# A change to a kernel

A Trainium2 kernel in Tile for eight cores. Each change is traced through the code before it is run; then its result is given, and at the end why.

## The inputs

From the reference program:

~~~python
kernel_name = 'mk_sandwich_d1_jaxref_r8_2fe901'
~~~

The reference program's inputs, by name, type and shape, before any split over the cores:

~~~text
L0_attn_x: bfloat16 [1, 2048, 128]
L0_attn_Wq: bfloat16 [128, 128]
L0_attn_Wk: bfloat16 [128, 128]
L0_attn_Wv: bfloat16 [128, 128]
L0_attn_gq: bfloat16 [8]
L0_attn_gk: bfloat16 [8]
L0_attn_Wo: bfloat16 [128, 128]
L0_attn_bo: bfloat16 [128]
L0_attn_ln_w: bfloat16 [128]
L0_attn_ln_b: bfloat16 [128]
L0_ffn_ln_gamma: bfloat16 [128]
L0_ffn_ln_beta: bfloat16 [128]
L0_ffn_router_w: bfloat16 [128, 8]
L0_ffn_gate_up_w: bfloat16 [8, 128, 1024]
L0_ffn_down_w: bfloat16 [8, 512, 128]
L0_ffn_shared_gate_up_w: bfloat16 [128, 256]
L0_ffn_shared_down_w: bfloat16 [128, 128]
~~~

## The kernel

This version passes the check below.

~~~python
import math
import numpy as np
import concourse.bass as bass
import concourse.tile as tile
from concourse import mybir
F32 = mybir.dt.float32
BF16 = mybir.dt.bfloat16
F16 = mybir.dt.float16
ACT = mybir.ActivationFunctionType
ALU = mybir.AluOpType
AX = mybir.AxisListType
NCORES = 8
D = 128
H = 16
HD = 8
TOK = 256
NT = TOK // 128
THRESH = 0.29514
SHARP = 15.0
EPS = 1e-5
E = 8
F = 512
FC = F // 128
SIG10 = 1.0 / (1.0 + math.exp(-10.0))
SIGM10 = 1.0 / (1.0 + math.exp(10.0))
ALL = [list(range(NCORES))]
GROUPS = [(0, 0), (0, 64), (1, 0), (1, 64)]
M = 64
HPM = 128 // M
def input_shard_spec():
    return {"L0_attn_x": (None, ("core_a", "core_b", "hbm"), None)}
def kernel(tc, ins, outs):
    nc = tc.nc
    out = outs[0]
    pid = nc.vector.partition_id()
    NG = len(GROUPS)
    eye = np.eye(128, dtype=np.float16)
    hm = np.zeros((128, H, 32), np.float16)
    for p in range(128):
        hm[p, p // HD, :] = 1.0
    rep = np.zeros((128, 128), np.float16)
    for p in range(128):
        rep[p % HD, p] = 1.0
    iot = np.tile(np.arange(E, dtype=np.float16), (128, 1))
    cen = (np.eye(128) - 1.0 / 128.0).astype(np.float16)
    eye_d = nc.inline_tensor(eye, name="eye_table")
    c16_d = nc.inline_tensor(np.concatenate([rep, hm.reshape(128, -1), iot, cen], axis=1), name="c16_table")
    pos = np.zeros((128, HPM), np.float32)
    for p in range(128):
        pos[p, (p // HD) % HPM] = 1.0
    c32 = np.concatenate([pos, np.full((128, 1), math.sqrt(EPS * D)), np.eye(128)[:, :2], np.ones((128, M))], axis=1).astype(np.float32)
    c32_d = nc.inline_tensor(c32, name="c32_table")
    with (
        tc.sbuf_pool(name="const", bufs=1) as cst,
        tc.sbuf_pool(name="work", bufs=2) as wk,
        tc.sbuf_pool(name="sig", bufs=7) as sgp,
        tc.psum_pool(name="ps_s", bufs=3) as ps_s,
        tc.psum_pool(name="ps_m", bufs=1) as ps_m,
        tc.sbuf_pool(name="gath", bufs=1) as gp,
        tc.manual_schedule(engines={mybir.EngineType.PE, mybir.EngineType.Activation, mybir.EngineType.DVE, mybir.EngineType.Pool}),
    ):
        x_sb = cst.tile([128, NT, D], BF16, name="x_sb")
        nc.sync.dma_start(out=x_sb[:], in_=ins["L0_attn_x"][0].rearrange("(n p) d -> p n d", p=128))
        ident = cst.tile([128, 128], F16, name="ident")
        nc.scalar.dma_start(out=ident[:], in_=eye_d[:])
        wall = cst.tile([128, 3, D], BF16, name="wall")
        nc.sync.dma_start(out=wall[:, 1, :], in_=ins["L0_attn_Wk"][:, :])
        nc.scalar.dma_start(out=wall[:, 0, :], in_=ins["L0_attn_Wq"][:, :])
        lnwb = cst.tile([128, 2], BF16, name="lnwb")
        nc.sync.dma_start(out=lnwb[:, 0:1], in_=ins["L0_attn_ln_w"][:].rearrange("(p o) -> p o", o=1))
        nc.sync.dma_start(out=lnwb[:, 1:2], in_=ins["L0_attn_ln_b"][:].rearrange("(p o) -> p o", o=1))
        consts = cst.tile([128, 256 + H * 32 + E], F16, name="consts")
        nc.sync.dma_start(out=consts[:], in_=c16_d[:])
        nc.sync.dma_start(out=wall[:, 2, :], in_=ins["L0_attn_Wv"][:, :])
        rep_t = consts[0:HD, 0:128]
        hmask = consts[:, 128 : 128 + H * 32].rearrange("p (h q) -> p h q", h=H)
        iota = consts[:, 128 + H * 32 : 128 + H * 32 + E]
        cen_t = consts[:, 128 + H * 32 + E :]
        g8 = cst.tile([HD, 2], BF16, name="g8")
        nc.gpsimd.dma_start(out=g8[:, 0:1], in_=ins["L0_attn_gq"][:].rearrange("(p o) -> p o", o=1))
        nc.gpsimd.dma_start(out=g8[:, 1:2], in_=ins["L0_attn_gk"][:].rearrange("(p o) -> p o", o=1))
        mhalf = cst.tile([128, 1], F32, name="mhalf")
        nc.gpsimd.memset(mhalf[:], -0.5)
        ones = cst.tile([128, 512], F16, name="ones")
        nc.vector.memset(ones[:], 1.0)
        mine = gp.tile([128, 2 * TOK], F16, name="mine")
        every = gp.tile([128, NCORES, 2 * TOK], F16, name="every")
        fin = gp.tile([128, NT, D], BF16, name="fin")
        evs = [gp.tile([M, NCORES, D], BF16, name=f"ev{g}") for g, (n, p0) in enumerate(GROUPS)]
        ccm = tc.collective(replica_groups=ALL, shared_outs=[every[:]] + [e[:] for e in evs], sems=1 + NG)
        cc = ccm.__enter__()
        warm = wk.tile([128, 1], F32, name="warm")
        nc.scalar.activation(out=warm[:], in_=ones[:, 0:1], func=ACT.Sqrt)
        idle_ps = ps_m.tile([128, 512], F32, name="idle_ps", tag="acc")
        def keep_warm(k, ps=None):
            for _ in range(k):
                nc.tensor.matmul(idle_ps[:] if ps is None else ps, lhsT=ones[:, 0:128], rhs=ones[:], start=True, stop=True, skip_group_check=True)
        keep_warm(7)
        st = wk.tile([128, NT, 6], F32, name="st")
        mv = cst.tile([128, NT, 2], F32, name="mv")
        xch = wk.tile([128, NT, D], F16, name="xch")
        for n in range(NT):
            nc.vector.bn_stats(out=st[:, n, :], in_=x_sb[:, n, :])
        for n in range(NT):
            nc.vector.bn_aggr(out=mv[:, n, :], in_=st[:, n, :])
        va = wk.tile([128, 2, NT], F32, name="va")
        nc.vector.tensor_scalar(out=va[:, 1, :], in0=mv[:, :, 1], scalar1=1.0 + EPS, scalar2=EPS * EPS, op0=ALU.mult, op1=ALU.add)
        nc.vector.tensor_scalar(out=va[:, 0, :], in0=mv[:, :, 1], scalar1=EPS, scalar2=None, op0=ALU.add)
        sd = wk.tile([128, 2, NT], F32, name="sd")
        nc.scalar.activation(out=sd[:], in_=va[:], func=ACT.Sqrt)
        rs = cst.tile([128, 2, NT], F32, name="rs")
        nc.vector.reciprocal(out=rs[:], in_=sd[:])
        for n in range(NT):
            nc.vector.tensor_scalar(out=xch[:, n, :], in0=x_sb[:, n, :], scalar1=mv[:, n, 0:1], scalar2=rs[:, 1, n : n + 1], op0=ALU.subtract, op1=ALU.mult)
        rv = wk.tile([128, NT], F32, name="rv")
        nc.vector.tensor_tensor(out=rv[:], in0=rs[:, 0, :], in1=sd[:, 1, :], op=ALU.mult)
        xT_ps = ps_s.tile([128, NT, 128], F16, name="xT_ps", tag="s")
        xT = wk.tile([128, NT, 128], F16, name="xT")
        xTs = wk.tile([128, NT, 128], F16, name="xTs")
        for n in range(NT):
            nc.tensor.transpose(xT_ps[:, n, :], xch[:, n, :], ident[:])
        keep_warm(1)
        for n in range(NT):
            nc.vector.tensor_scalar(out=xTs[:, n, :], in0=xT_ps[:, n, :], scalar1=lnwb[:, 0:1], scalar2=lnwb[:, 1:2], op0=ALU.mult, op1=ALU.add)
        nc.scalar.copy(out=xT[:], in_=xT_ps[:])
        qk_ps = ps_s.tile([128, NT, 512], F32, name="qk_ps", tag="s")
        for n in range(NT):
            nc.tensor.matmul(qk_ps[:, n, 0 : 2 * D], lhsT=xTs[:, n, :], rhs=wall[:, 0:2, :], start=True, stop=True)
        vg_ps = ps_s.tile([128, 2, 512], F32, name="vg_ps", tag="s")
        for n in range(NT):
            nc.tensor.matmul(vg_ps[:, 0, n * D : (n + 1) * D], lhsT=xT[:, n, :], rhs=wall[:, 2, :], start=True, stop=True)
        nc.tensor.matmul(vg_ps[:, 0, NT * D : NT * D + 2], lhsT=rep_t, rhs=g8[:], start=True, stop=True)
        gcol = cst.tile([128, 2], F32, name="gcol")
        keep_warm(4)
        qT = cst.tile([128, TOK], F16, name="qT")
        sq = wk.tile([128, NT, 2 * H, HD], F32, name="sq")
        ss = wk.tile([128, NT, 2 * H], F32, name="ss")
        nrm = wk.tile([128, NT, 2 * H], F32, name="nrm")
        rn = wk.tile([128, NT, 2 * H], F32, name="rn")
        qkh = wk.tile([128, NT, 2 * H, HD], F16, name="qkh")
        dummy = wk.tile([128, 1], F32, name="dummy")
        qmg = [cst.tile([128, H, M], F16, name=f"qm{g}") for g, (n, p0) in enumerate(GROUPS)]
        def make_qm(g, h0, h1):
            n, p0 = GROUPS[g]
            m = M
            a = m // 32
            nc.vector.tensor_tensor(
                out=qmg[g][:, h0:h1, :].rearrange("p h (a q) -> p h a q", q=32),
                in0=qT[:, n * 128 + p0 : n * 128 + p0 + m].rearrange("p (o a q) -> p o a q", o=1, q=32).to_broadcast([128, h1 - h0, a, 32]),
                in1=hmask[:, h0:h1, :].unsqueeze(2).to_broadcast([128, h1 - h0, a, 32]),
                op=ALU.mult,
            )
        v_sb = wk.tile([128, NT, D], F32, name="v_sb")
        bd = cst.tile([128, 2, H, HD], F16, name="bd")
        def l2_scale(n):
            nc.vector.scalar_tensor_tensor(
                out=qkh[:, n],
                in0=rn[:, n, :].unsqueeze(2).to_broadcast([128, 2 * H, HD]),
                scalar=1e12,
                in1=qk_ps[:, n, 0 : 2 * D].rearrange("p (h d) -> p h d", d=HD),
                op0=ALU.min,
                op1=ALU.mult,
            )
        def l2_transpose(n):
            qkT_ps = ps_m.tile([128, 2, 128], F16, name="qkT_ps", tag="m")
            for t in (0, 1):
                nc.tensor.transpose(qkT_ps[:, t, :], qkh[:, n, t * H : (t + 1) * H, :].rearrange("p h d -> p (h d)"), ident[:])
            return qkT_ps
        def l2_copy(n, qkT_ps):
            nc.vector.tensor_copy(out=qT[:, n * 128 : (n + 1) * 128], in_=qkT_ps[:, 0, :])
            nc.vector.tensor_copy(out=mine[:, n * 128 : (n + 1) * 128], in_=qkT_ps[:, 1, :])
        for n in range(NT):
            nc.scalar.activation(out=sq[:, n].rearrange("p a b -> p (a b)"), in_=qk_ps[:, n, 0 : 2 * D], func=ACT.Square)
            nc.vector.tensor_reduce(out=ss[:, n, :], in_=sq[:, n], axis=AX.X, op=ALU.add)
        nc.scalar.copy(out=gcol[:], in_=vg_ps[:, 0, NT * D : NT * D + 2])
        for n in range(NT):
            nc.scalar.activation(out=nrm[:, n, :], in_=ss[:, n, :], func=ACT.Sqrt)
        nc.scalar.activation(out=dummy[:], in_=nrm[:, NT - 1, 0:1], func=ACT.Sigmoid)
        nc.vector.reciprocal(out=rn[:, 0, :], in_=nrm[:, 0, :])
        l2_scale(0)
        t0_ps = l2_transpose(0)
        keep_warm(2)
        nc.vector.reciprocal(out=rn[:, 1, :], in_=nrm[:, 1, :])
        l2_copy(0, t0_ps)
        make_qm(0, 0, 8)
        make_qm(0, 8, 16)
        l2_scale(1)
        make_qm(1, 0, 8)
        for n in range(NT):
            nc.scalar.activation(out=v_sb[:, n, :], in_=vg_ps[:, 0, n * D : (n + 1) * D], func=ACT.Copy, scale=rv[:, n : n + 1])
        for t in (1, 0):
            nc.gpsimd.tensor_scalar(out=bd[:, t], in0=hmask[:, :, 0:HD], scalar1=gcol[:, t : t + 1], scalar2=None, op0=ALU.mult)
        flags = {"started": False}
        accs = {}
        kv = [mine] + [None] * (NCORES - 1)
        def unit_list(g, js):
            m = M
            kts = [(j, n) for j in js for n in range(NT)]
            cols = [(j, n, c) for j, n in kts for c in range(0, H * m, 512)]
            return [(g, cols[i : i + 2]) for i in range(0, len(cols), 2)]
        def emit_s(u, split=False):
            g, cols = u
            ps = ps_s.tile([128, 2, 512], F32, name="s_ps", tag="s")
            q = qmg[g][:].rearrange("p h q -> p (h q)")
            for k, (j, n, c) in enumerate(cols):
                r = slice(64 * k, 64 * k + 64) if split else slice(0, 128)
                nc.tensor.matmul(ps[:, k, :], lhsT=kv[j][r, n * 128 : (n + 1) * 128], rhs=q[r, c : c + 512], start=True, stop=True)
            return ps
        def emit_sig(ps):
            sg = sgp.tile([128, 2, 512], F16, name="sg")
            nc.scalar.activation(out=sg[:], in_=ps[:], func=ACT.Sigmoid, bias=-SHARP * THRESH, scale=SHARP)
            return sg
        def emit_av(u, sg):
            g, cols = u
            m = M
            w = HD * (128 // m)
            acc = accs["acc"]
            for k, (j, n, c) in enumerate(cols):
                for b in range(4):
                    i = c // 128 + b
                    nc.tensor.matmul(
                        acc[:, g, i * w : (i + 1) * w],
                        lhsT=sg[:, k, b * 128 : (b + 1) * 128],
                        rhs=kv[j][:, TOK + n * 128 + i * w : TOK + n * 128 + (i + 1) * w],
                        start=not flags["started"],
                        stop=True,
                        skip_group_check=True,
                    )
                    flags["started"] = True
        EARLY = 4
        sched = []
        for g in range(EARLY):
            sched += [(u, False) for u in unit_list(g, [0])]
        NEARLY = len(sched)
        for g in range(NG):
            us = unit_list(g, range(0 if g >= EARLY else 1, NCORES))
            sched += [(u, i == len(us) - 1) for i, u in enumerate(us)]
        ahead, pend = [], []
        def push_sig():
            u, ps, last = ahead.pop(0)
            pend.append((u, emit_sig(ps), last))
        def push_s(i, split=False, lead=2):
            u, last = sched[i]
            ahead.append((u, emit_s(u, split), last))
            if len(ahead) > lead:
                push_sig()
        push_s(0, lead=0)
        t1_ps = l2_transpose(1)
        l2_copy(1, t1_ps)
        push_s(1, lead=0)
        make_qm(1, 8, 16)
        for n in range(NT):
            nc.tensor.matmul(vg_ps[:, 1, n * D : (n + 1) * D], lhsT=mine[:, n * 128 : (n + 1) * 128], rhs=bd[:, 1].rearrange("p h d -> p (h d)"), start=True, stop=True)
        nc.vector.tensor_tensor(out=mine[:, TOK:], in0=vg_ps[:, 1, 0 : NT * D], in1=v_sb[:].rearrange("p n d -> p (n d)"), op=ALU.mult)
        inc = cc.remote_dma_broadcast_einops(every[:], mine[:], remote_sem=cc.sems[0], repeat="R p f -> S p R f")
        cc.wait_inc(cc.sems[0], inc, acquire=[every[:]])
        accs["acc"] = ps_m.tile([128, NG, D], F32, name="acc", tag="acc")
        make_qm(2, 0, H)
        make_qm(3, 0, H)
        for i in range(2, NEARLY):
            push_s(i)
            if len(pend) > 1:
                pu, psg, pl = pend.pop(0)
                emit_av(pu, psg)
        last_copy = None
        for j in range(1, NCORES):
            t = cst.tile([128, 2 * TOK], F16, name=f"kv{j}")
            last_copy = nc.vector.tensor_copy(out=t[:], in_=every[:, bass.ds((pid + j) % NCORES, 1), :].rearrange("p o f -> p (o f)"))
            kv[j] = t
        def later(d):
            tc.add_manual_dep(d.ins, last_copy.ins.name, mybir.DependencyInfo(mybir.DependencyClass.Sync, mybir.DependencyReason.DATA), reason="after the gather")
        def load(shape, src, name, dt=BF16):
            t = cst.tile(shape, dt, name=name)
            later(nc.sync.dma_start(out=t[:], in_=src))
            return t
        wo = load([128, D], ins["L0_attn_Wo"][:, :], "wo")
        c32_t = load([128, HPM + 3 + M], c32_d[:], "c32", F32)
        bob = load([128, D], ins["L0_attn_bo"][:].partition_broadcast(128), "bob")
        gbb = cst.tile([128, 2], BF16, name="gbb")
        later(nc.sync.dma_start(out=gbb[:, 0:1], in_=ins["L0_ffn_ln_gamma"][:].rearrange("(p o) -> p o", o=1)))
        later(nc.sync.dma_start(out=gbb[:, 1:2], in_=ins["L0_ffn_ln_beta"][:].rearrange("(p o) -> p o", o=1)))
        rw = load([128, E], ins["L0_ffn_router_w"][:, :], "rw")
        sgu = load([128, 256], ins["L0_ffn_shared_gate_up_w"][:, :], "sgu")
        sdn = load([128, D], ins["L0_ffn_shared_down_w"][:, :], "sdn")
        guw = cst.tile([128, E, 2 * F], BF16, name="guw")
        dnw = cst.tile([128, E, FC, D], BF16, name="dnw")
        for e in range(E):
            later(nc.sync.dma_start(out=guw[:, e, :], in_=ins["L0_ffn_gate_up_w"][e]))
            later(nc.sync.dma_start(out=dnw[:, e, :, :], in_=ins["L0_ffn_down_w"][e].rearrange("(c p) d -> p c d", p=128)))
        gMg = []
        xc = cst.tile([128, NT, D], F32, name="xc")
        var1 = cst.tile([128, NT], F32, name="var1")
        boc = cst.tile([128, D + 1], F32, name="boc")
        woc = cst.tile([128, D], F16, name="woc")
        bo16 = cst.tile([2, D + 1], F16, name="bo16")
        def setup():
            yield
            for n in range(NT):
                nc.vector.tensor_scalar(out=xc[:, n, :], in0=x_sb[:, n, :], scalar1=mv[:, n, 0:1], scalar2=None, op0=ALU.subtract)
            nc.vector.tensor_scalar(out=var1[:], in0=mv[:, :, 1], scalar1=1.0 + EPS, scalar2=1.0 + EPS + EPS * EPS, op0=ALU.mult, op1=ALU.add)
            for _ in range(6):
                yield
            wom = wk.tile([128, 2], F32, name="wom")
            nc.vector.tensor_reduce(out=wom[:, 0:1], in_=wo[:], axis=AX.X, op=ALU.add)
            nc.vector.tensor_reduce(out=wom[:, 1:2], in_=bob[:], axis=AX.X, op=ALU.add)
            nc.vector.tensor_scalar(out=wom[:], in0=wom[:], scalar1=1.0 / D, scalar2=None, op0=ALU.mult)
            nc.vector.tensor_scalar(out=woc[:], in0=wo[:], scalar1=wom[:, 0:1], scalar2=None, op0=ALU.subtract)
            nc.vector.tensor_scalar(out=boc[:, 0:D], in0=bob[:], scalar1=wom[:, 1:2], scalar2=None, op0=ALU.subtract)
            nc.vector.tensor_copy(out=boc[:, D:], in_=c32_t[:, HPM : HPM + 1])
            nc.vector.tensor_copy(out=bo16[:], in_=boc[0:2])
            bo32 = wk.tile([2, D + 1], F32, name="bo32")
            nc.vector.tensor_tensor(out=bo32[:], in0=boc[0:2], in1=bo16[:], op=ALU.subtract)
            nc.vector.tensor_scalar(out=bo32[:], in0=bo32[:], scalar1=c32_t[0:2, HPM + 2 : HPM + 3], scalar2=None, op0=ALU.mult)
            nc.vector.scalar_tensor_tensor(out=bo16[:], in0=bo16[:], scalar=c32_t[0:2, HPM + 1 : HPM + 2], in1=bo32[:], op0=ALU.mult, op1=ALU.add)
            for g, (n, p0) in enumerate(GROUPS):
                if g >= EARLY:
                    make_qm(g, 0, H)
                yield
                yield
                gt_ps = ps_m.tile([128, M], F32, name="gt_ps", tag="m")
                nc.tensor.matmul(gt_ps[:], lhsT=bd[:, 0].rearrange("p h d -> p (h d)"), rhs=qT[:, n * 128 + p0 : n * 128 + p0 + M], start=True, stop=True)
                gM = cst.tile([128, HPM, M], F32, name=f"gM{g}")
                for hh in range(HPM):
                    nc.vector.tensor_scalar(out=gM[:, hh, :], in0=gt_ps[:], scalar1=c32_t[:, hh : hh + 1], scalar2=None, op0=ALU.mult)
                gMg.append(gM)
        flags.update(t=0, m=0)
        def m_take(tail, d=2):
            if tail:
                return
            while flags["m"] > flags["t"]:
                yield
            flags["m"] = flags["t"] + d
        def rest(g, tail):
            n, p0 = GROUPS[g]
            m = M
            P = slice(p0, p0 + m)
            acc = accs["acc"]
            mt = "acc" if tail else "m"
            cg = wk.tile([128, D], F16, name="cg", tag="cg")
            nc.vector.tensor_copy(out=cg[:], in_=acc[:, g, :])
            def warm_up(k):
                if tail and flags["m"] <= flags["t"]:
                    gw = ps_m.tile([128, 512], F32, name="idle2_ps", tag="m")
                    keep_warm(k, gw[:])
            def wait(k):
                for _ in range(1 if tail else k):
                    yield
            yield from wait(2)
            yield from m_take(tail)
            cT_ps = ps_m.tile([128, 128], F16, name="cT_ps", tag=mt)
            nc.tensor.transpose(cT_ps[:], cg[:], ident[:])
            cT = wk.tile([128, HPM, m], F16, name="cT", tag="cT")
            nc.vector.tensor_tensor(out=cT[:], in0=cT_ps[:].rearrange("p (a b) -> p a b", a=HPM), in1=gMg[g][:], op=ALU.mult)
            warm_up(1)
            yield from wait(1)
            yield from m_take(tail)
            a_ps = ps_m.tile([128, D + 1], F32, name="a_ps", tag=mt)
            if tail:
                nc.tensor.matmul(a_ps[P, :], lhsT=ones[0:2, 0:m], rhs=bo16[:], start=True, stop=False)
            for hh in range(HPM):
                nc.tensor.matmul(a_ps[P, 0:D], lhsT=cT[:, hh, :], rhs=woc[:], start=hh == 0 and not tail, stop=hh == HPM - 1)
            warm_up(1)
            if tail:
                a = a_ps
            else:
                a = wk.tile([128, D + 1], F32, name="a", tag=f"a{g}", bufs=1)
                nc.gpsimd.memset(a[P, D:], math.sqrt(EPS * D))
                nc.vector.tensor_tensor(out=a[P, 0:D], in0=a_ps[P, 0:D], in1=boc[P, 0:D], op=ALU.add)
            s = wk.tile([128, 2], F32, name="s12", tag=f"s12{g}", bufs=1)
            junk = wk.tile([128, 2, D + 1], F32, name="junk", tag="junk")
            if tail:
                nc.scalar.activation(out=junk[P, 0], in_=a[P], func=ACT.Square, scale=1.0 / math.sqrt(D), accum_out=s[P, 0:1])
            else:
                nc.vector.scalar_tensor_tensor(out=junk[P, 0], in0=a[P], scalar=1.0 / D, in1=a[P], op0=ALU.mult, op1=ALU.mult, accum_out=s[P, 0:1])
            nc.vector.scalar_tensor_tensor(
                out=junk[P, 1, 0:D], in0=a[P, 0:D], scalar=2.0 * (1.0 + EPS) / D, in1=xc[P, n, :], op0=ALU.mult, op1=ALU.mult, accum_out=s[P, 1:2]
            )
            r1 = wk.tile([128, 1], F32, name="r1", tag="r1")
            nc.gpsimd.tensor_tensor(out=r1[P], in0=s[P, 0:1], in1=mhalf[P], op=ALU.pow)
            yield from wait(3)
            v2 = wk.tile([128, 2], F32, name="v2", tag="v2")
            nc.vector.scalar_tensor_tensor(out=v2[P, 0:1], in0=r1[P], scalar=-EPS * (1.0 + EPS), in1=s[P, 1:2], op0=ALU.mult, op1=ALU.add)
            nc.vector.scalar_tensor_tensor(out=v2[P, 1:2], in0=v2[P, 0:1], scalar=r1[P], in1=var1[P, n : n + 1], op0=ALU.mult, op1=ALU.add)
            r2 = wk.tile([128, 1], F32, name="r2", tag="r2")
            nc.gpsimd.tensor_tensor(out=r2[P], in0=v2[P, 1:2], in1=mhalf[P], op=ALU.pow)
            x1c = wk.tile([128, D], F32, name="x1c", tag=f"x1c{g}", bufs=1)
            nc.vector.scalar_tensor_tensor(out=x1c[P], in0=a[P, 0:D], scalar=r1[P], in1=xc[P, n, :], op0=ALU.mult, op1=ALU.add)
            yield from wait(2)
            xb = wk.tile([128, D], F16, name="xb", tag="xb")
            nc.vector.tensor_scalar(out=xb[P], in0=x1c[P], scalar1=r2[P], scalar2=None, op0=ALU.mult)
            yield
            yield from m_take(tail)
            bT_ps = ps_m.tile([128, 128], F16, name="bT_ps", tag=mt)
            nc.tensor.transpose(bT_ps[:, :m], xb[P], ident[P, p0 : p0 + m])
            warm_up(1)
            bT = wk.tile([128, 128], F16, name="bT", tag=f"bT{g}", bufs=1)
            nc.vector.tensor_scalar(out=bT[:, :m], in0=bT_ps[:, :m], scalar1=gbb[:, 0:1], scalar2=gbb[:, 1:2], op0=ALU.mult, op1=ALU.add)
            yield from wait(1)
            combT = wk.tile([128, E, 128], F16, name="bTc", tag=f"bTc{g}", bufs=1)
            def gate_mm(gu, es):
                nf = FC if es[0] < E else 1
                for k, e in enumerate(es):
                    for f in range(nf):
                        lw = guw[:, e, f * 128 : (f + 1) * 128] if e < E else sgu[:, 0:128]
                        o = (k * nf + f) * m
                        nc.tensor.matmul(gu[:, 0, o : o + m], lhsT=lw, rhs=bT[:, :m], start=True, stop=True)
            def up_mm(gu, es):
                nf = FC if es[0] < E else 1
                for k, e in enumerate(es):
                    for f in range(nf):
                        lw = guw[:, e, F + f * 128 : F + (f + 1) * 128] if e < E else sgu[:, 128:256]
                        o = (k * nf + f) * m
                        nc.tensor.matmul(gu[:, 1, o : o + m], lhsT=lw, rhs=combT[:, e, :m] if e < E else bT[:, :m], start=True, stop=True)
            def clip_part(gu, w, src=None):
                gc = wk.tile([128, 512], F16, name="gc", tag=f"gc{g}", bufs=5)
                nc.vector.tensor_scalar(out=gc[:, :w], in0=gu[:, 0, :w] if src is None else src[:, :w], scalar1=-10.0, scalar2=10.0, op0=ALU.max, op1=ALU.min)
                return gc
            def sigma(gc, w):
                sgm = wk.tile([128, 512], F16, name="sgm", tag=f"sgm{g}", bufs=5)
                nc.scalar.activation(out=sgm[:, :w], in_=gc[:, :w], func=ACT.Sigmoid)
                return sgm
            def p_part(gu, gc, w, up=None):
                p = wk.tile([128, 512], BF16, name="p", tag=f"p{g}", bufs=5)
                nc.vector.tensor_tensor(out=p[:, :w], in0=gc[:, :w], in1=gu[:, 1, :w] if up is None else up[:, :w], op=ALU.mult)
                return p
            def h_part(p, sgm, w):
                h = wk.tile([128, 512], BF16, name="h", tag=f"h{g}", bufs=5)
                nc.vector.tensor_tensor(out=h[:, :w], in0=p[:, :w], in1=sgm[:, :w], op=ALU.mult)
                return h
            def router():
                l_ps = ps_m.tile([128, E], F32, name="l_ps", tag=mt)
                nc.tensor.matmul(l_ps[P], lhsT=bT[:, :m], rhs=rw[:], start=True, stop=True)
                mx = wk.tile([128, 8], F32, name="mx", tag="mx")
                nc.vector.max(out=mx[P], in_=l_ps[P])
                ix = wk.tile([128, 8], mybir.dt.uint32, name="ix", tag="ix")
                nc.vector.max_index(out=ix[P], in_max=mx[P], in_values=l_ps[P])
                ixf = wk.tile([128, 2], F32, name="ixf", tag="ixf")
                nc.vector.tensor_copy(out=ixf[P], in_=ix[P, 0:2])
                return mx, ixf
            def router_weights(mx, ixf):
                w2 = wk.tile([128, 2], F32, name="w2", tag="w2")
                nc.scalar.activation(out=w2[P, 0:1], in_=mx[P, 1:2], func=ACT.Sigmoid, bias=mx[P, 0:1], scale=-1.0)
                nc.scalar.activation(out=w2[P, 1:2], in_=mx[P, 0:1], func=ACT.Sigmoid, bias=mx[P, 1:2], scale=-1.0)
                cm = wk.tile([128, 2, E], F32, name="cm", tag="cm")
                for i in range(2):
                    nc.vector.tensor_scalar(out=cm[P, i], in0=iota[P], scalar1=ixf[P, i : i + 1], scalar2=w2[P, i : i + 1], op0=ALU.is_equal, op1=ALU.mult)
                comb = wk.tile([128, E], F16, name="comb", tag="comb")
                nc.vector.tensor_tensor(out=comb[P], in0=cm[P, 0], in1=cm[P, 1], op=ALU.add)
                return comb
            def spread(comb):
                cb = ps_m.tile([128, 512], F32, name="cb", tag=mt)
                for e in range(E):
                    nc.tensor.matmul(
                        cb[:, e * m : (e + 1) * m], lhsT=comb[P, e : e + 1].to_broadcast([m, 128]), rhs=ident[P, p0 : p0 + m], start=True, stop=True
                    )
                nc.vector.tensor_tensor(
                    out=combT[:, :, :m],
                    in0=cb[:, : E * m].rearrange("p (e q) -> p e q", e=E),
                    in1=bT[:, :m].rearrange("p (o q) -> p o q", o=1).to_broadcast([128, E, m]),
                    op=ALU.mult,
                )
            be = 128 // m
            batches = [[E]] + [list(range(i, i + be)) for i in range(0, E, be)]
            NB = len(batches)
            ys = []
            def y_mm(k, h):
                es = batches[k]
                nf = FC if es[0] < E else 1
                for i, e in enumerate(es):
                    for f in range(nf):
                        o = (i * nf + f) * m
                        nc.tensor.matmul(
                            ys[0][:, :m],
                            lhsT=dnw[:, e, f, :] if e < E else sdn[:],
                            rhs=h[:, o : o + m],
                            start=k == 0,
                            stop=k == NB - 1 and i == len(es) - 1 and f == nf - 1,
                            skip_group_check=True,
                        )
            def width(k):
                return len(batches[k]) * (FC if k else 1) * m
            def new_gu():
                return ps_s.tile([128, 2, 512], F32, name="gu_ps", tag="s")
            ws = [width(k) for k in range(NB)]
            yield from m_take(tail)
            gus, gcs, ps, sgs, hs = [], [], [], [], []
            gks = {}
            def act_copy(k, half):
                gks[k, half] = wk.tile([128, 512], BF16 if half else F16, name="gk", tag="gk", bufs=6)
                nc.scalar.copy(out=gks[k, half][:, : ws[k]], in_=gus[k][:, half, : ws[k]])
            if not tail:
                def part(k):
                    gus.append(new_gu())
                    gate_mm(gus[k], batches[k])
                    up_mm(gus[k], batches[k])
                    if flags.get("drain"):
                        act_copy(k, 0)
                        act_copy(k, 1)
                    else:
                        gcs.append(clip_part(gus[k], ws[k]))
                rt = router()
                part(0)
                ps.append(p_part(gus[0], gcs[0], ws[0]))
                yield
                yield
                yield
                comb = router_weights(*rt)
                yield
                yield
                sgs.append(sigma(gcs[0], ws[0]))
                yield from m_take(tail)
                spread(comb)
                yield
                yield
                hs.append(h_part(ps[0], sgs[0], ws[0]))
                yend = 3 * (NB - 2) + 7
                ny = 0
                for t in range(yend + 3):
                    for k in range(1, NB):
                        dt = t - 3 * (k - 1)
                        by_act = (k, 0) in gks
                        if dt == 0:
                            part(k)
                        elif dt == (3 if by_act else 1):
                            if by_act:
                                sgs.append(sigma(gcs[k], ws[k]))
                            ps.append(p_part(gus[k], gcs[k], ws[k], gks.get((k, 1))))
                        elif by_act and dt == 2:
                            gcs.append(clip_part(None, ws[k], gks[k, 0]))
                        elif by_act and dt == 4:
                            nc.tensor.matmul(gus[k][:, 0, :], lhsT=sdn[:], rhs=ps[k][:], start=True, stop=True, skip_group_check=True)
                        elif dt == 4:
                            sgs.append(sigma(gcs[k], ws[k]))
                        elif dt == (7 if by_act else 6):
                            hs.append(h_part(ps[k], sgs[k], ws[k]))
                    if not ys and (t == yend or flags.get("drain")):
                        yield from m_take(tail, 1000)
                        ys.append(ps_m.tile([128, 128], F32, name="yT_ps", tag=mt))
                    while ys and ny < NB and (t >= max(yend, yend + ny - 2) or flags.get("drain") and t >= 3 * (ny - 1) + 8):
                        y_mm(ny, hs[ny])
                        ny += 1
                    if t < yend + 2:
                        yield
            else:
                rt = router()
                def gate(k):
                    gus.append(new_gu())
                    gate_mm(gus[k], batches[k])
                gate(0)
                up_mm(gus[0], batches[0])
                gate(1)
                yield
                comb = router_weights(*rt)
                act_copy(1, 0)
                gate(2)
                act_copy(2, 0)
                gcs.append(clip_part(gus[0], ws[0]))
                ps.append(p_part(gus[0], gcs[0], ws[0]))
                gcs.append(clip_part(None, ws[1], gks[1, 0]))
                gcs.append(clip_part(None, ws[2], gks[2, 0]))
                spread(comb)
                sgs.append(sigma(gcs[0], ws[0]))
                yield
                gate(3)
                act_copy(3, 0)
                for k in (1, 2):
                    sgs.append(sigma(gcs[k], ws[k]))
                hs.append(h_part(ps[0], sgs[0], ws[0]))
                gcs.append(clip_part(None, ws[3], gks[3, 0]))
                for k in (1, 2, 3):
                    up_mm(gus[k], batches[k])
                ps.append(p_part(gus[1], gcs[1], ws[1]))
                act_copy(2, 1)
                sgs.append(sigma(gcs[3], ws[3]))
                act_copy(3, 1)
                hs.append(h_part(ps[1], sgs[1], ws[1]))
                ys.append(ps_m.tile([128, 128], F32, name="yT_ps", tag=mt))
                y_mm(0, hs[0])
                gate(4)
                up_mm(gus[4], batches[4])
                act_copy(4, 0)
                y_mm(1, hs[1])
                yield
                ps.append(p_part(gus[2], gcs[2], ws[2], gks[2, 1]))
                hs.append(h_part(ps[2], sgs[2], ws[2]))
                yield
                y_mm(2, hs[2])
                ps.append(p_part(gus[3], gcs[3], ws[3], gks[3, 1]))
                hs.append(h_part(ps[3], sgs[3], ws[3]))
                yield
                gcs.append(clip_part(None, ws[4], gks[4, 0]))
                sgs.append(sigma(gcs[4], ws[4]))
                ps.append(p_part(gus[4], gcs[4], ws[4]))
                y_mm(3, hs[3])
                yield
                hs.append(h_part(ps[4], sgs[4], ws[4]))
                f_ps = ps_s.tile([128, D + 1], F32, name="fl_ps", tag="s")
                nc.tensor.matmul(f_ps[P, D:], lhsT=c32_t[0:1, HPM + 3 :], rhs=c32_t[0:1, HPM : HPM + 1], start=True, stop=True, skip_group_check=True)
                xr = wk.tile([128, D], F32, name="xr", tag=f"xr{g}", bufs=1)
                nc.gpsimd.tensor_scalar(out=xr[P], in0=x1c[P], scalar1=mv[P, n, 0:1], scalar2=None, op0=ALU.add)
                y_mm(4, hs[4])
            yT = wk.tile([128, 128], F16, name="yT", tag="yT")
            nc.vector.tensor_copy(out=yT[:, :m], in_=ys[0][:, :m])
            if not tail:
                flags["m"] = flags["t"] + 1
                yield
                yield
            yield from m_take(tail)
            if not tail:
                f_ps = ps_m.tile([128, D + 1], F32, name="f_ps", tag=mt)
            nc.tensor.matmul(f_ps[P, 0:D], lhsT=yT[:, :m], rhs=cen_t, start=True, stop=True, skip_group_check=True)
            s3 = wk.tile([128, 1], F32, name="s3", tag="s3")
            junk2 = wk.tile([128, D + 1], F32, name="junk2", tag="junk2")
            if tail:
                f = f_ps
                nc.scalar.activation(out=junk2[P], in_=f[P], func=ACT.Square, scale=1.0 / math.sqrt(D), accum_out=s3[P])
            else:
                f = wk.tile([128, D + 1], F32, name="f", tag=f"f{g}", bufs=1)
                nc.gpsimd.memset(f[P, D:], math.sqrt(EPS * D))
                nc.vector.tensor_copy(out=f[P, 0:D], in_=f_ps[P, 0:D])
                nc.vector.scalar_tensor_tensor(out=junk2[P], in0=f[P], scalar=1.0 / D, in1=f[P], op0=ALU.mult, op1=ALU.mult, accum_out=s3[P])
            r3 = wk.tile([128, 1], F32, name="r3", tag="r3")
            nc.gpsimd.tensor_tensor(out=r3[P], in0=s3[P], in1=mhalf[P], op=ALU.pow)
            if not tail:
                xr = wk.tile([128, D], F32, name="xr", tag=f"xr{g}", bufs=1)
                nc.vector.tensor_scalar(out=xr[P], in0=x1c[P], scalar1=mv[P, n, 0:1], scalar2=None, op0=ALU.add)
                yield
                yield
                yield
            nc.vector.scalar_tensor_tensor(out=fin[P, n, :], in0=f[P, 0:D], scalar=r3[P], in1=xr[P], op0=ALU.mult, op1=ALU.add)
            yield
            ev = evs[g]
            k = cc.remote_dma_broadcast_einops(ev[:], fin[P, n, :], remote_sem=cc.sems[1 + g], repeat="R p f -> S p R f")
            cc.wait_inc(cc.sems[1 + g], k, acquire=[ev[:]])
            nc.sync.dma_start(out=out[0].rearrange("(r t) d -> t r d", r=NCORES)[n * 128 + p0 : n * 128 + p0 + m], in_=ev[:])
        running = [setup()]
        def step():
            flags["t"] += 1
            for r in list(running):
                if next(r, "end") == "end":
                    running.remove(r)
        def pop_av():
            pu, psg, pl = pend.pop(0)
            emit_av(pu, psg)
            if pl:
                r = rest(pu[0], pu[0] == NG - 1)
                next(r)
                running.append(r)
            return pl
        hold = 0
        for i in range(NEARLY, len(sched)):
            push_s(i, split=hold > 0)
            step()
            for _ in range(2):
                if not hold and len(pend) > 1 and pop_av():
                    hold = 3
                if _ == 0:
                    step()
            hold = max(hold - 1, 0)
        push_sig()
        flags["drain"] = True
        step()
        pop_av()
        push_sig()
        pop_av()
        gw = ps_s.tile([128, 512], F32, name="idle3_ps", tag="s")
        keep_warm(1, gw[:])
        pop_av()
        last = running.pop()
        flags["t"] += 1
        for k in (2, 1, 3, 3, 1, 1, 1, 1, 2, 2, 2, 2, 3, 3, 3):
            for _ in range(k):
                step()
            if next(last, "end") == "end":
                break
        while running:
            step()
        ccm.__exit__(None, None, None)
~~~

## The check

Each version is built for the chip and then run in the instruction-level simulator with its race detector on. The run must end, and the outputs must be finite and agree with the reference within bounds. A version can fail by a data race, a semaphore race, a deadlock, NaN or inf, wrong values, a read of memory that it has not written, or a refusal by the build. The simulator fills memory that was never written with NaN and refuses most reads of bytes that still belong to an earlier tile. Tile gives a tile its slot at its first write; tiles of one tag take their slots in the order in which the code first writes them, while other ready work may be reordered; a deadlock over slots is found when the kernel is built.

## Change 1, to the kernel above

~~~diff
--- before.py
+++ after.py
@@ -525,10 +525,13 @@
                             if by_act:
                                 sgs.append(sigma(gcs[k], ws[k]))
                             ps.append(p_part(gus[k], gcs[k], ws[k], gks.get((k, 1))))
+                            if k == NB - 1:
+                                flags["parts", g] = True
                         elif by_act and dt == 2:
                             gcs.append(clip_part(None, ws[k], gks[k, 0]))
-                        elif by_act and dt == 4:
-                            nc.tensor.matmul(gus[k][:, 0, :], lhsT=sdn[:], rhs=ps[k][:], start=True, stop=True, skip_group_check=True)
+                        elif by_act and dt == 4 and k < NB - 1:
+                            for b in range(2):
+                                nc.tensor.matmul(gus[k][:, b, :], lhsT=sdn[:], rhs=ps[k][:], start=True, stop=True, skip_group_check=True)
                         elif dt == 4:
                             sgs.append(sigma(gcs[k], ws[k]))
                         elif dt == (7 if by_act else 6):
@@ -546,33 +549,34 @@
                 def gate(k):
                     gus.append(new_gu())
                     gate_mm(gus[k], batches[k])
+                while not flags.get(("parts", g - 1)):
+                    yield
                 gate(0)
                 up_mm(gus[0], batches[0])
                 gate(1)
                 yield
+                gcs.append(clip_part(gus[0], ws[0]))
+                ps.append(p_part(gus[0], gcs[0], ws[0]))
                 comb = router_weights(*rt)
                 act_copy(1, 0)
                 gate(2)
                 act_copy(2, 0)
-                gcs.append(clip_part(gus[0], ws[0]))
-                ps.append(p_part(gus[0], gcs[0], ws[0]))
+                gate(3)
+                sgs.append(sigma(gcs[0], ws[0]))
                 gcs.append(clip_part(None, ws[1], gks[1, 0]))
+                act_copy(3, 0)
+                sgs.append(sigma(gcs[1], ws[1]))
+                spread(comb)
                 gcs.append(clip_part(None, ws[2], gks[2, 0]))
-                spread(comb)
-                sgs.append(sigma(gcs[0], ws[0]))
-                yield
-                gate(3)
-                act_copy(3, 0)
-                for k in (1, 2):
-                    sgs.append(sigma(gcs[k], ws[k]))
-                hs.append(h_part(ps[0], sgs[0], ws[0]))
-                gcs.append(clip_part(None, ws[3], gks[3, 0]))
+                sgs.append(sigma(gcs[2], ws[2]))
                 for k in (1, 2, 3):
                     up_mm(gus[k], batches[k])
+                gcs.append(clip_part(None, ws[3], gks[3, 0]))
+                hs.append(h_part(ps[0], sgs[0], ws[0]))
+                yield
                 ps.append(p_part(gus[1], gcs[1], ws[1]))
                 act_copy(2, 1)
                 sgs.append(sigma(gcs[3], ws[3]))
-                act_copy(3, 1)
                 hs.append(h_part(ps[1], sgs[1], ws[1]))
                 ys.append(ps_m.tile([128, 128], F32, name="yT_ps", tag=mt))
                 y_mm(0, hs[0])
@@ -585,11 +589,11 @@
                 hs.append(h_part(ps[2], sgs[2], ws[2]))
                 yield
                 y_mm(2, hs[2])
-                ps.append(p_part(gus[3], gcs[3], ws[3], gks[3, 1]))
-                hs.append(h_part(ps[3], sgs[3], ws[3]))
-                yield
+                ps.append(p_part(gus[3], gcs[3], ws[3]))
                 gcs.append(clip_part(None, ws[4], gks[4, 0]))
                 sgs.append(sigma(gcs[4], ws[4]))
+                hs.append(h_part(ps[3], sgs[3], ws[3]))
+                yield
                 ps.append(p_part(gus[4], gcs[4], ws[4]))
                 y_mm(3, hs[3])
                 yield
@@ -659,7 +663,6 @@
             hold = max(hold - 1, 0)
         push_sig()
         flags["drain"] = True
-        step()
         pop_av()
         push_sig()
         pop_av()
@@ -668,7 +671,7 @@
         pop_av()
         last = running.pop()
         flags["t"] += 1
-        for k in (2, 1, 3, 3, 1, 1, 1, 1, 2, 2, 2, 2, 3, 3, 3):
+        for k in (4, 1, 2, 2, 1, 1, 1, 2, 3, 3, 3, 3, 3, 3, 3):
             for _ in range(k):
                 step()
             if next(last, "end") == "end":
~~~

### Trace

1. The hunks, in order.
 - Non-tail loop: `flags["parts", g] = True` after the last `p_part`. The `by_act and dt == 4` arm gains `k < NB - 1` and now writes both banks of `gus[k]` (tag "s").
 - Tail: a `while not flags.get(("parts", g - 1))` guard; then clip, sigma, `p_part`, `gate(3)` and `spread` are reordered. `act_copy(3, 1)` is removed (tag "gk").
 - Later in the tail: `p_part` 3 reads `gus[3]` directly, and `hs[3]` moves after the clip and sigma of 4.
 - After the main loop: one `step()` is removed.
 - The tuple of steps per tail advance changes, still with 15 entries.

2. The `dt == 4` arm. For k = 4 made by ACT, the narrowed condition is false, so control falls to `elif dt == 4: sgs.append(sigma(gcs[k], ws[k]))`. Does a surplus sigma corrupt an index? `sgs` already holds 0..4, because k = 4 was appended at dt 3; the surplus lands at `sgs[5]`, and `hs[4]` uses `sgs[4]`. Its tile is the sixth of `sgm2` with `bufs=5`. `sgs[0]` was last read by `h_part(ps[0], sgs[0], ws[0])`, emitted before the loop, so a slot frees. It reads `gcs[4]`, the fifth `gc2` tile of five, still intact. One useless ACT instruction results.

3. The doubled filler matmuls for k = 2, 3. `sdn` is bf16 [128,128], `ps[k]` is bf16 with all 512 columns written (2 experts x 4 chunks x 64), and each output is one 2 KiB bank. Each follows `act_copy(k, 0)` and `act_copy(k, 1)`, the only readers of `gus[k]`, since `p_part` takes `gks.get((k, 1))`. Tile orders the overwrite after those reads, and nothing reads the filler.

4. Timing of group 2. `NEARLY` is 8 and `len(sched)` is 64. One unit is popped per iteration, unit i-3, with catch-up after holds. Last units 21, 35, 49 pop at i = 24, 38, 52. After group 2's first `next`, i = 52 gives one step and i = 53..63 give 22, so s = 23 at the loop's end.

5. Delay by `m_take`. Undelayed, the router is at s12 and loop trip t is at s = 19 + t. Group 0 takes `m` for 1000 at its s35, which is group 1's s7, and releases at s9. Group 1 takes bT at s10, then loses s12 to group 0's `f_ps` and runs its router at s14, two late. Group 1's hold is therefore group 2's s9..s11; group 2 takes bT at s12, loses s14, and runs its router at s16, four late. So t = 0 is at s23, the last main-loop step: part(1) is not by ACT, and parts 2, 3, 4 at s26, s29, s32 are. The flag is set at t = 12, s35.

6. Does the tail finish in 15 advances? The first `next` in `pop_av` stops at the wait after `cg`. Advances 1 to 5 stop at the waits after cT, r1, x1c, xb and bT. Advance 6 runs the router and meets the guard after 4+1+2+2+1+1 = 11 steps, s34: not set, one yield. One more step gives s35, so advance 7 passes to the yield after `gate(1)`. Then come yields after `hs[0]`, `y_mm(1)`, `hs[2]`, `hs[3]`, `y_mm(3)` and `fin`: advances 8 to 13. Advance 14 ends. One spare remains, so the broadcast and output DMA are emitted.

7. Slots of tag "s": three, two banks each. At the loop's end the live tiles are units 62, 63 and group 2's `gus[1]`. With the step removed, `p_part` 1 is no longer before `idle3_ps`. Does that block it? The two `push_sig()` calls read 62 and 63 first, so two slots have all accessors emitted, and the idle tile takes 62's. `gus[2]` at s26 and `gus[3]` at s29 take 63's and the idle slot; `gus[4]` at s32 takes that of `gus[1]`, finished at s24.

8. Tail tiles on the same tag. gate(0) after s35 takes group 2's `gus[2]` slot (filler at s30), gate(1) takes `gus[3]`'s (filler at s33), gate(2) takes `gus[4]`'s (copies at s32; excluding k = 4 from the filler keeps it untouched). gate(3) needs tail `gus[0]`, whose last reader `ps.append(p_part(gus[0], gcs[0], ws[0]))` is now emitted above gate(2). gate(4) needs `gus[1]`, whose `p_part` precedes it. `fl_ps` needs `gus[2]`, whose last reader is `act_copy(2, 1)`. Every release precedes the first write that needs it, so fixed engine order closes no cycle.

9. Tag "gk", six buffers. Group 2 writes six; the tail writes (1,0), (2,0), (3,0), (2,1), (4,0). The first five group-2 tiles are last read by clips at dt 2 or `p_part` at dt 3, the latest at s34 for (4,0); the guard puts all before the tail's copies.

10. Tags "acc" and "m", one bank each. The tail's order is cT, a, bT, l, cb, yT; `l_ps` is read inside `router()`, and cb by `spread` before yT's first write. Could `warm_up` contend for "m" with group 2's `yT_ps`? At s24, the first of four steps before advance 1, group 2 takes `m` for 1000, so `flags["m"] <= flags["t"]` is false and no idle tile is made.

11. Data order in the tail. Clips append 0,1,2,3,4; sigmas 0,1,2,3,4; `ps` and `hs` likewise. `combT` is written by `spread(comb)` before `up_mm` of 1..3; `comb` precedes it. `y_mm(3)` follows `hs[3]`, and `y_mm(4)` follows `hs[4]`. `gks[3, 1]` has no remaining reader.

12. Operand legality. `p_part` 3 reads `gc` in SBUF and `gus[3][:, 1, :512]` in PSUM: one PSUM tensor input, which the Trainium skill's PSUM page allows on VectorE (two would read the second as zeros). Its output is bf16 in SBUF. `gus[3]` keeps its slot until that read; gate(4) and `fl_ps` take other slots.

13. Endings. Group 2 reaches its broadcast near s47, the tail near s55; `cc.sems[1 + g]` are separate and every core emits the same order. Shapes and increments are untouched.

14. Weighing. The surplus sigma is the one unintended effect, and it harms no index or slot. The riskiest new access is gate(3) reusing tail `gus[0]`'s banks, closed by the `p_part` emitted before gate(2); next is the advance count, 14 of 15. No fault was found; the forecast is that the version passes.

Verdict before the run: it passes the check (chance of passing: 88 in 100).

### Result

The version passed the check.

## Why change 1 passed

A near version deadlocked:

~~~text
concourse.bass_interp.DeadlockException: Deadlock detected!
Tile gu_ps_1885 (needed by I-1886, InstMatmult from kernel.py::406) is waiting for a slot of tag 's' of pool 'ps_s' (bufs=3); all of that tag's slots are held by gu_ps_1794, gu_ps_1847, gu_ps_1874.
If the tiles on a line above must be live at the same time, raise bufs= for their tag or give some of them another tag.
Core 0, ins I-1887, InstMatmult from kernel.py::406 deadlocked waiting for instruction I-1886, InstMatmult from kernel.py::406 to start in instruction I-1887
Core 0, ins I-1888, InstMatmult from kernel.py::406 deadlocked waiting for instruction I-1887, InstMatmult from kernel.py::406 to start in instruction I-1888
[cut]
~~~

From that version to this one:

~~~diff
--- before.py
+++ after.py
@@ -526,7 +526,9 @@
                                 sgs.append(sigma(gcs[k], ws[k]))
                             ps.append(p_part(gus[k], gcs[k], ws[k], gks.get((k, 1))))
+                            if k == NB - 1:
+                                flags["parts", g] = True
                         elif by_act and dt == 2:
                             gcs.append(clip_part(None, ws[k], gks[k, 0]))
-                        elif by_act and dt == 4:
+                        elif by_act and dt == 4 and k < NB - 1:
                             for b in range(2):
                                 nc.tensor.matmul(gus[k][:, b, :], lhsT=sdn[:], rhs=ps[k][:], start=True, stop=True, skip_group_check=True)
@@ -548,4 +550,6 @@
                     gus.append(new_gu())
                     gate_mm(gus[k], batches[k])
+                while not flags.get(("parts", g - 1)):
+                    yield
                 gate(0)
                 up_mm(gus[0], batches[0])
~~~

The tightest place is the tail's `gate(3)` on tag "s" (three slots). The near version stopped there. One id per tile or instruction fits: `gate(2)` is gu_ps_1874, eight matmuls reach 1882, `act_copy(2, 0)` takes two ids, `gate(3)` opens 1885. Counting back, gu_ps_1847 is `gate(1)`, with four ids from group 2's sigma and `p_part` at s35 in between. The 53 ids before that, from `part(4)` at s32 to the tail's `up_mm` of 0 at s34, make gu_ps_1794 group 2's `gus[4]`.

Without the guard the tail wrote gates 0 and 1 at s34 and entered `gate(2)` and `gate(3)` right after s35. Group 2's filler on `gus[4]`, under `elif by_act and dt == 4:`, comes at s36, so it stood behind `gate(3)` on TensorE. The other holders awaited `up_mm` of 1 and 2, also behind it. `gate(2)` had taken the slot of tail `gus[0]`.

Now `and k < NB - 1` makes the copies at s32 the last access of `gus[4]`, so `gate(2)` takes that slot and `gate(3)` gets that of `gus[0]`. The guard also moves gates 2 and 3 past s37. By count either edit alone breaks the cycle (not run).

The rule, from the message and Tile's first-write allocation: a slot's last access must not stand behind the write that needs the slot.

On a chip. No chip run of this version is shown, and a pass in the simulator leaves that open.

The trace in hindsight. Step 8 decided it: it named the copies at s32 as the last use of group 2's `gus[4]`, credited the exclusion of k = 4 from the filler, and closed `gate(3)` with the earlier `p_part` on tail `gus[0]`. The last step picked that same `gate(3)` as the riskiest access, and it is where the near version stopped. Recounts agree: 64 units, s23 at the loop's end, 11 steps to s34, 14 of 15 advances, the end at s55. The near version's ids support the s34 and s35 timing of steps 5 and 6. The pass settles the surplus sigma of step 2 and the "gk" count of step 9 for the check.

To carry over. When pool tiles of one pipeline stage are first written while another stage still runs, list for each slot its last access, filler matmuls included, and check that it is emitted before the write that needs the slot on the same in-order engine.
